# A change to a kernel

A Trainium2 kernel in raw Bass. Each change is traced through the code before it is run; then its result is given, and at the end why.

## The inputs

From the reference program:

~~~python
kernel_name = 'mk_cond_seq_d2_seqx_r4_4ecc62'
~~~

The reference program's inputs, by name, type and shape:

~~~text
x: float32 [16, 256, 256]
cond_1024: float32 [16, 256]
mask_BxS_bf1: bool [16, 256]
L0_cond_w_proj: float32 [512, 256]
L0_cond_b_proj: float32 [512]
L0_cond_rms_weight: float32 [256]
L1_cond_wq: float32 [256, 256]
L1_cond_bq: float32 [256]
L1_cond_wk: float32 [256, 256]
L1_cond_bk: float32 [256]
L1_cond_wv: float32 [256, 256]
L1_cond_bv: float32 [256]
L1_cond_wo: float32 [256, 256]
L1_cond_bo: float32 [256]
L1_cond_ln1_g: float32 [256]
L1_cond_ln1_b: float32 [256]
L1_cond_ada1_w: float32 [256, 512]
L1_cond_ada1_b: float32 [512]
L1_cond_ln2_g: float32 [256]
L1_cond_ln2_b: float32 [256]
L1_cond_ada2_w: float32 [256, 512]
L1_cond_ada2_b: float32 [512]
L1_cond_ff_w1: float32 [256, 1024]
L1_cond_ff_b1: float32 [1024]
L1_cond_ff_w2: float32 [1024, 256]
L1_cond_ff_b2: float32 [256]
~~~

## The kernel

This version passes the check below. Parts that the changes do not touch are left out, as marked.

~~~python
from contextlib import ExitStack
import numpy as np
import concourse.bass as bass
from concourse import mybir
F32 = mybir.dt.float32
F32R = mybir.dt.float32r
U8 = mybir.dt.uint8
ACT = mybir.ActivationFunctionType
ALU = mybir.AluOpType
AX = mybir.AxisListType
P = 128
NB, SEQ, D = 16, 256, 256
NH, HD = 16, 16
FF = 1024
NT = SEQ // P
KD = D // P
MF = FF // P
PAIRS = NH // 2
QUADS = NH // 4
STK = 64
VW = 32
EPS_RMS, EPS_LN, EPS_Q = 1e-6, 1e-5, 1e-5
ROUND = 1.5 * 2.0 ** 23
MASKED = 1e30
V_G, V_B, V_ADA, V_BV, V_F1, V_SPLIT, V_SEL = 0, 4, 8, 16, 18, 26, 27
V_ONE = V_SEL + NB
V_N = V_ONE + 1
R_QK, R_O, R_F, R_N = 0, 2 * D, 3 * D, 4 * D
SETUP_COND = 10
SETUP_WSUM = SETUP_COND + 1
SETUP_WQ = SETUP_WSUM + 2 * KD + 7
SETUP_EMB = SETUP_WQ + 4
SETUP_AFF = SETUP_EMB + 4
SETUP_ALL = SETUP_AFF + 5
PE_CT, PE_SUM, PE_EMB, PE_ADA = 1, 2, 3, 4
def build(nc, x_in, cond, cond_t, mask, wproj_t, rows48, vecs, bias_row, rope, ident_in,
          wqkv_in, wo_in, ada1_in, ada2_in, w1_in, w2_in, out):
    with ExitStack() as ctx:
        def sb(name, shape, dt=F32):
            return ctx.enter_context(nc.sbuf_tensor(name, shape, dt))
        def pb(name, shape):
            return ctx.enter_context(nc.psum_tensor(name, shape, F32))
        def sem(name):
            return ctx.enter_context(nc.semaphore(name))
        X = sb("X", [P, NB * NT, D])
        wqkv = sb("wqkv", [P, 2, KD, 3 * D], F32R)
        wo = sb("wo", [P, 2, KD, D], F32R)
        w2 = sb("w2", [P, 2, MF, D], F32R)
        w1_raw = sb("w1_raw", [P, KD, FF])
        vec = sb("vec", [P, V_N])
        rope_sb = sb("rope_sb", [P, 2, NT, HD])
        ident = sb("ident", [P, P])
        ones_r = sb("ones_r", [P, P], F32R)
        all_ones = sb("all_ones", [P, P])
        brow_r = sb("brow_r", [P, R_N], F32R)
        mask_u8 = sb("mask_u8", [P, NB, NT], U8)
        mask_f = sb("mask_f", [P, NB, NT])
        mask_b = sb("mask_b", [P, NB, NT])
        c_st = sb("c_st", [NB, 4])
        condT = sb("condT", [P, KD, NB])
        cqT = sb("cqT", [P, KD, 48])
        w_st = sb("w_st", [P, 4])
        r16 = sb("r16", [48, 3 * D])
        emb_r = sb("emb_r", [48, 2 * D], F32R)
        sel_b = sb("sel_b", [48, P], F32R)
        aff = sb("aff", [P, 2, 2 * KD, NB])
        aff_s = sb("aff_s", [P, 2, 2 * KD, NB])
        ss = sb("ss", [P, NT])
        ss2 = sb("ss2", [P, NT])
        rin = sb("rin", [P, NT])
        sq_junk = sb("sq_junk", [P, NT, D])
        bn = sb("bn", [P, NT, 6])
        mv = sb("mv", [P, NT, 2])
        var2 = sb("var2", [P, NT])
        rstd = sb("rstd", [P, NT])
# ... lines 76 to 95 left out
        onT = sb("onT", [P, 2, KD, SEQ], F32R)
# ... lines 97 to 105 left out
        wo_raw = rot_flat[:, KD * 3 * D:KD * 4 * D].rearrange("p (k n) -> p k n", k=KD)
        w2_raw = oT[:].rearrange("p u g n -> p (u g n)").rearrange("p (m n) -> p m n", m=MF)
        w1 = tok[:].rearrange("p t a h s -> p (t a h s)").rearrange("p (a k n) -> p a k n", a=2, k=KD)
        g_f = [src.rearrange("p (u m n) -> p u m n", u=2, m=2)[:, u] for src in (
            qk[:].rearrange("p t n -> p (t n)"), rot_flat[:, 2 * NT * D:4 * NT * D]) for u in range(2)]
        g_h, g_l = qst, kst
        yout = rot_flat[:, 0:2 * NT * D].rearrange("p (u t n) -> p u t n", u=2, t=NT)
        s1 = pb("s1", [P, 2, NT, SEQ])
        s2 = pb("s2", [P, 2, NT, SEQ])
        po = pb("po", [P, 2 * SEQ])
        mb = [pb(f"mb{i}", [P, 512]) for i in range(3)]
        ld = {k: sem("ld_" + k) for k in ("wp", "c16", "ident", "ada", "small", "wqkv", "w2", "w1")}
        x_loaded = [sem("x_loaded0"), sem("x_loaded1")]
        zeroed = sem("zeroed")
        dve_setup = sem("dve_setup")
        act_setup = sem("act_setup")
        pool_setup = sem("pool_setup")
        pe_setup = sem("pe_setup")
        squared, rin_s, rin_ready, scaled, x1_ready = (sem(n) for n in ("squared", "rin_s", "rin_ready", "scaled", "x1_ready"))
        bn_s, mv_ready, rstd_s, rstd_ready, xh_ready = (sem(n) for n in ("bn_s", "mv_ready", "rstd_s", "rstd_ready", "xh_ready"))
        sel_ready, ab_done = sem("sel_ready"), sem("ab_done")
        xt_done, h_f, h_hi, hT_ready = (sem(n) for n in ("xt_done", "h_f", "h_hi", "hT_ready"))
        qk_done, rotated, summed, hi_ready, tok_ready = (sem(n) for n in ("qk_done", "rotated", "summed", "hi_ready", "tok_ready"))
        tq_done = [sem("tq_done0"), sem("tq_done1")]
        stk_ready = [sem("stk_ready0"), sem("stk_ready1")]
        s1_done, maxed, mt_done, mrow_ready = (sem(n) for n in ("s1_done", "maxed", "mt_done", "mrow_ready"))
        max_in = [sem("max_in0"), sem("max_in1")]
        s2_done, exped, pv_done, ot_ready = (sem(n) for n in ("s2_done", "exped", "pv_done", "ot_ready"))
        v_done, v_ready, vmask_ready = sem("v_done"), sem("v_ready"), sem("vmask_ready")
        bt_done, rec_ready, on_ready, ont_done, on_f, on_hi, ont_ready = (
            sem(n) for n in ("bt_done", "rec_ready", "on_ready", "ont_done", "on_f", "on_hi", "ont_ready"))
        wo_done, x2_ready = sem("wo_done"), sem("x2_ready")
        bn2_s, mv2_ready, rstd2_s, rstd2_ready, xh2_ready = (sem(n) for n in ("bn2_s", "mv2_ready", "rstd2_s", "rstd2_ready", "xh2_ready"))
        xt2_done, h2_f, h2_hi, h2T_ready, f1_done = (sem(n) for n in ("xt2_done", "h2_f", "h2_hi", "h2T_ready", "f1_done"))
        gelued, g_hi, g_ready, f2_done, y_ready = (sem(n) for n in ("gelued", "g_hi", "g_ready", "f2_done", "y_ready"))
        stored = [sem("stored0"), sem("stored1")]
        def ff_bank(m):
            return (s1, s2)[m // 4][:, m // 2 % 2, m % 2, :]
        def wait(eng, s, value):
            if not isinstance(value, int) or value > 0:
                eng.wait_ge(s, value)
        def pipeline(eng, iteration):
            for b in range(-3, 2):
                iteration(b, b % 2, b // 2)
            with eng.Fori(0, (NB - 5) // 2) as i:
                for u in range(2):
                    iteration(i * 2 + (2 + u), u, i + 1)
            for b in range(2 + (NB - 5) // 2 * 2, NB):
                iteration(b, b % 2, b // 2)
        def live(b):
            return not isinstance(b, int) or 0 <= b < NB
        def first(b):
            return isinstance(b, int) and b == -3
        def last(b):
            return isinstance(b, int) and b == NB - 1
        def feed_forward(eng, iteration):
            for n in range(1, 4):
                iteration(n, n % 2, n // 2)
            with eng.Fori(0, (NB - 5) // 2) as i:
                for u in range(2):
                    iteration(i * 2 + (4 + u), u, i + 2)
            for n in range(4 + (NB - 5) // 2 * 2, NB + 1):
                iteration(n, n % 2, n // 2)
        block = ctx.enter_context(nc.Block())
        def by(s, per, n):
            return lambda batch: (s, batch * per + n)
        USES = [(0, 1, by(stk_ready[1], 4, 1)), (1, 1, by(stk_ready[1], 4, 2)),
# ... lines 173 to 184 left out
        def bank(k):
            return mb[USES[k][0]]
# ... lines 187 to 197 left out
        def _(sp):
            sp.dma_start(c16, cond).then_inc(ld["c16"], 16)
            sp.dma_start(wp, wproj_t.rearrange("(k p) n -> p k n", p=P)).then_inc(ld["wp"], 16)
            sp.dma_start(ident[:], ident_in).then_inc(ld["ident"], 16)
            sp.dma_start(condT[:], cond_t.rearrange("(k p) n -> p k n", p=P)).then_inc(ld["ada"], 16)
            for n, a in enumerate((ada1_in, ada2_in)):
                sp.dma_start(ada_sb[n], a.rearrange("(k p) n -> p k n", p=P)).then_inc(ld["ada"], 16)
            sp.dma_start(r16[:], rows48).then_inc(ld["small"], 16)
            sp.dma_start(vec[:], vecs).then_inc(ld["small"], 16)
            sp.dma_start(rope_sb[:], rope).then_inc(ld["small"], 16)
            sp.dma_start(mask_u8[:], mask).then_inc(ld["small"], 16)
            sp.wait_ge(zeroed, 1)
            sp.dma_start(brow[0:1, :], bias_row).then_inc(ld["small"], 16)
            sp.dma_start(brow[32:33, :], bias_row).then_inc(ld["small"], 16)
            def load_x(b, par):
                sp.dma_start(X[:, bass.ds(b * NT, NT), :],
                             x_in[bass.ds(b * SEQ, SEQ), :].rearrange("(t p) n -> p t n", p=P)).then_inc(x_loaded[par], 16)
            load_x(0, 0)
            sp.dma_start(wqkv_raw, wqkv_in.rearrange("(k p) n -> p k n", p=P)).then_inc(ld["wqkv"], 16)
            load_x(1, 1)
            sp.dma_start(wo_raw, wo_in.rearrange("(k p) n -> p k n", p=P)).then_inc(ld["wqkv"], 16)
            sp.dma_start(w2_raw, w2_in.rearrange("(m p) n -> p m n", p=P)).then_inc(ld["w2"], 16)
            for b in (2, 3):
                sp.wait_ge(x_loaded[b % 2], 16)
                load_x(b, b % 2)
            sp.dma_start(w1_raw[:], w1_in.rearrange("(k p) n -> p k n", p=P)).then_inc(ld["w1"], 16)
            def maxima_to_stacks(par, u):
                for j in range(2):
                    sp.dma_start(qst[STK * j:STK * j + 1, par, 4 * u:4 * u + 4, :].bitcast(F32),
                                 mrow[32 * u + 4 * j:32 * u + 4 * j + 4, :].bitcast(F32)).then_inc(max_in[u], 16)
            def iteration(b, par, hb):
                if live(b):
                    wait(sp, mrow_ready, 2 * b + 2)
                    maxima_to_stacks(par, 1)
                if live(b) and live(b + 4):
                    wait(sp, x_loaded[par], (hb + 2) * 16)
                    load_x(b + 4, par)
                if live(b + 1):
                    wait(sp, mrow_ready, 2 * b + 3)
                    maxima_to_stacks(1 - par, 0)
            pipeline(sp, iteration)
            def store(n, par, hn):
                if live(n - 1):
                    wait(sp, y_ready, n)
                    sp.dma_start(out[bass.ds((n - 1) * SEQ, SEQ), :].rearrange("(t p) n -> p t n", p=P),
                                 yout[:, 1 - par]).then_inc(stored[1 - par], 16)
            feed_forward(sp, store)
            for s in stored:
                sp.wait_ge(s, 16 * NB // 2)
        @block.gpsimd
        def _(pool):
# ... lines 249 to 257 left out
            g.memset(val[:], 0.0).then_inc(zeroed, 1)
            pool.wait_ge(zeroed, 9)
            g.memset(tok[:, :, 0, :, 1:2].bitcast(F32), 1.0).then_inc(zeroed, 1)
            g.memset(tok[:, :, 1, :, 0:1].bitcast(F32), 1.0).then_inc(zeroed, 1)
            pool.wait_ge(zeroed, 11)
            def on_lower(n):
                if live(n):
                    wait(pool, on_hi, n + 1)
                    g.tensor_tensor(onT[:, 1], onf[:], onT[:, 0].bitcast(F32), ALU.subtract).then_inc(ont_ready, 1)
            def iteration(b, par, hb):
                f, s, l = b + 2, b + 1, b + 3
                def inverse_rms():
                    if live(l):
                        wait(pool, squared, l + 1)
                        g.tensor_tensor(ss2[:], ss[:], eps_rms[:], ALU.add).then_inc(rin_s, 1)
                        wait(pool, rin_s, l + 1)
                        wait(pool, scaled, l)
                        g.tensor_tensor(rin[:], ss2[:], neg_half[:, 0:NT], ALU.pow).then_inc(rin_ready, 1)
                if live(l):
                    wait(pool, ab_done, l)
                    g.tensor_copy(sel_b[:], vec[0:48, bass.ds(l + V_SEL, 1)].to_broadcast([48, P])).then_inc(sel_ready, 1)
                if isinstance(b, int) and b < 0:
                    inverse_rms()
                if live(f):
                    wait(pool, h_hi, f + 1)
                    g.tensor_tensor(hT[:, par, 1], hf[:], hT[:, par, 0].bitcast(F32), ALU.subtract).then_inc(hT_ready, 1)
                if not isinstance(b, int) or b >= 0:
                    inverse_rms()
                def add(t):
                    if live(f):
                        wait(pool, rotated, 2 * f + t + 1)
                        wait(pool, hi_ready, 2 * (f - 1) + t + 1)
                        g.tensor_tensor(qk[:, t, :], rot[:, t, 0, :], rot[:, t, 1, :], ALU.add).then_inc(summed, 1)
                if live(s):
                    wait(pool, pv_done, 4 * b)
                    for t in range(NT):
                        m = g.tensor_copy(val[:, 1 - par, t, :, HD:HD + 1],
                                          mask_f[:, bass.ds(s, 1), t:t + 1].to_broadcast([P, NH, 1]))
                    m.then_inc(vmask_ready, 1)
                add(0)
                add(1)
                if first(b):
                    for n, (w, raw) in enumerate(((wqkv[:], wqkv_raw), (wo[:], wo_raw), (w2[:], w2_raw))):
                        pool.wait_ge(act_setup, n + 1)
                        g.tensor_tensor(w[:, 1], raw, w[:, 0].bitcast(F32), ALU.subtract).then_inc(pool_setup, 1)
                def lower(t):
                    if live(f):
                        wait(pool, hi_ready, 2 * f + t + 1)
                        slots = tok[:, t].rearrange("p a h (s e) -> p a h s e", e=HD)
                        src = qk[:, t, :].rearrange("p (a h e) -> p a h e", a=2, e=HD)
                        g.tensor_tensor(slots[:, 0, :, 3, :], src[:, 0], slots[:, 0, :, 1, :].bitcast(F32), ALU.subtract)
                        g.tensor_tensor(slots[:, 1, :, 2, :], src[:, 1], slots[:, 1, :, 1, :].bitcast(F32), ALU.subtract)
                        g.tensor_copy(slots[:, 1, :, 0, 1:2],
                                      mask_b[:, bass.ds(f, 1), t:t + 1].to_broadcast([P, NH, 1])).then_inc(tok_ready, 1)
                lower(0)
                if live(l):
                    wait(pool, mv_ready, l + 1)
                    g.tensor_tensor(var2[:], mv[:, :, 1], eps_ln[:], ALU.add).then_inc(rstd_s, 1)
                    wait(pool, rstd_s, l + 1)
                    wait(pool, xh_ready, l)
                    g.tensor_tensor(rstd[:], var2[:], neg_half[:], ALU.pow).then_inc(rstd_ready, 1)
                lower(1)
                if last(b):
                    rstd2(0)
                    pool.wait_ge(act_setup, 4)
                    g.tensor_tensor(w1[:, 1], w1_raw[:], w1[:, 0].bitcast(F32), ALU.subtract).then_inc(pool_setup, 1)
                    h2_lower(0, 0)
                on_lower(b - 1)
            pool.wait_ge(ld["small"], 16 * 6)
            def rstd2(n):
                if live(n):
                    wait(pool, mv2_ready, n + 1)
                    g.tensor_tensor(var2[:], mv[:, :, 1], eps_ln[:], ALU.add).then_inc(rstd2_s, 1)
                    wait(pool, rstd2_s, n + 1)
                    wait(pool, xh2_ready, n)
                    g.tensor_tensor(rstd[:], var2[:], neg_half[:], ALU.pow).then_inc(rstd2_ready, 1)
            def h2_lower(n, par):
                if live(n):
                    wait(pool, h2_hi, n + 1)
                    g.tensor_tensor(hT[:, par, 1], hf[:], hT[:, par, 0].bitcast(F32), ALU.subtract).then_inc(h2T_ready, 1)
            def g_lower(n, par, i):
                if live(n):
                    wait(pool, g_hi, 4 * n + i + 1)
                    m = slice(2 * i, 2 * i + 2)
                    g.tensor_tensor(g_l[:, par, m, :], g_f[i], g_h[:, par, m, :].bitcast(F32), ALU.subtract).then_inc(g_ready, 1)
            def ff_iteration(n, par, hn):
                rstd2(n + 1)
                g_lower(n, par, 0)
                g_lower(n, par, 1)
                h2_lower(n + 1, 1 - par)
                g_lower(n, par, 2)
                g_lower(n, par, 3)
            pipeline(pool, iteration)
            rstd2(1)
            g_lower(0, 0, 0)
            h2_lower(1, 1)
            g_lower(0, 0, 1)
            on_lower(NB - 1)
            g_lower(0, 0, 2)
            g_lower(0, 0, 3)
            feed_forward(pool, ff_iteration)
        @block.scalar
        def _(act):
            def exp(b, p):
                if live(b):
                    wait(act, s2_done, 8 * b + p + 1)
                    if p % 2 == 0:
                        wait(act, pv_done, 4 * b + p // 2 - 1)
                    nc.scalar.activation(prob[:, (p // 2) % 2, 2 * (p % 2):2 * (p % 2) + 2].rearrange("p j t n -> p (j t n)"),
                                         s2[:].rearrange("p j t n -> p (j t n)"), ACT.Exp,
                                         scale=1.0 / float(np.sqrt(HD))).then_inc(exped, 1)
            def mix_out(b, par, g):
                if live(b):
                    wait(act, pv_done, 4 * b + g + 1)
                    wait(act, bt_done, 2 * (b - 1))
                    nc.scalar.copy(oT[:, par, g, :], po[:, 0:SEQ]).then_inc(ot_ready, 1)
            def stack(n, par, u, w):
                if live(n):
                    t, keys = w // 2, w % 2
                    src = bank((U_STK0, U_STK1)[u][w])[:].rearrange("p (i n) -> p i n", i=4)
                    wait(act, tq_done[u], 4 * n + w + 1)
                    wait(act, s2_done, 8 * (n - 2) + 4 * (u + 1))
                    nc.scalar.copy((qst, kst)[keys][:, par, 4 * u:4 * u + 4, t * P:(t + 1) * P], src).then_inc(stk_ready[u], 1)
            def hi(f, t):
                if live(f):
# ... lines 383 to 387 left out
                    nc.scalar.copy(slots[:, 1, :, 1:4:2, :],
                                   src[:, 1].to_broadcast([P, NH, 2, HD])).then_inc(hi_ready, 1)
            def mix_affine(n):
                if live(n):
                    wait(act, ont_done, n + 1)
                    wait(act, ont_ready, n)
                    for k in range(KD):
                        a = nc.scalar.activation(onf[:, k, :], bank(U_ONT)[:, k * SEQ:(k + 1) * SEQ], ACT.Identity,
                                                 bias=vec[:, V_BV + k:V_BV + k + 1])
                    a.then_inc(on_f, 1)
# ... lines 398 to 405 left out
            def gelu(n, i):
                if live(n):
                    wait(act, f1_done, 4 * n + i + 1)
                    wait(act, g_ready, 4 * (n - 1) + i + 1)
                    for u in range(2):
                        m = 2 * i + u
                        a = nc.scalar.activation(g_f[i][:, u, :], ff_bank(m), ACT.Gelu, bias=vec[:, V_F1 + m:V_F1 + m + 1])
                    a.then_inc(gelued, 1)
            def ff_iteration(n, par, hn):
                gelu(n, 0)
                gelu(n, 1)
                affine2(n + 1, mb[1])
                gelu(n, 2)
                gelu(n, 3)
            def iteration(b, par, hb):
                f, s, l = b + 2, b + 1, b + 3
                if isinstance(b, int) and b == 0:
                    act.wait_ge(pool_setup, 3)
                exp(b, 0)
                mix_out(b - 1, 1 - par, 3)
                stack(s, 1 - par, 1, 0)
                stack(s, 1 - par, 1, 1)
                exp(b, 1)
                stack(s, 1 - par, 1, 2)
                stack(s, 1 - par, 1, 3)
                if live(l):
                    wait(act, x_loaded[1 - par], (hb + 2 + par) * 16)
                    wait(act, rin_ready, l)
                    for t in range(NT):
                        q = nc.scalar.activation(sq_junk[:, t, :], X[:, bass.ds(l * NT + t, 1), :].rearrange("p o n -> p (o n)"),
                                                 ACT.Square, scale=1.0 / float(np.sqrt(D)), accum_out=ss[:, t:t + 1])
                    q.then_inc(squared, 1)
                if first(b):
                    act.wait_ge(ld["wqkv"], 32)
                    nc.scalar.copy(wqkv[:, 0], wqkv_raw).then_inc(act_setup, 1)
                    nc.scalar.copy(wo[:, 0], wo_raw).then_inc(act_setup, 1)
                    act.wait_ge(ld["w2"], 16)
                    nc.scalar.copy(w2[:, 0], w2_raw).then_inc(act_setup, 1)
                    act.wait_ge(dve_setup, SETUP_AFF)
                exp(b, 2)
                if last(b):
                    affine2(0, x2_bank0)
                exp(b, 3)
                mix_out(b, par, 0)
                hi(f, 0)
                exp(b, 4)
                hi(f, 1)
                exp(b, 5)
                mix_affine(b - 1)
                mix_out(b, par, 1)
                stack(f, par, 0, 0)
                stack(f, par, 0, 1)
                exp(b, 6)
                stack(f, par, 0, 2)
                stack(f, par, 0, 3)
                exp(b, 7)
                mix_out(b, par, 2)
                if last(b + 1):
                    act.wait_ge(ld["w1"], 16)
                    act.wait_ge(tq_done[1], 4 * NB)
                    nc.scalar.copy(w1[:, 0], w1_raw[:]).then_inc(act_setup, 1)
                if last(b):
                    act.wait_ge(summed, 2 * NB)
                    act.wait_ge(tok_ready, 2 * NB)
                if live(l):
                    wait(act, xt_done, l + 1)
                    wait(act, hT_ready, l)
                    for k in range(KD):
                        a = nc.scalar.activation(hf[:, k, :], bank(U_XT)[:, k * SEQ:(k + 1) * SEQ], ACT.Identity,
                                                 bias=aff[:, 1, k, bass.ds(l, 1)], scale=aff[:, 0, k, bass.ds(l, 1)])
                    a.then_inc(h_f, 1)
# ... lines 477 to 486 left out
        def _(dve):
            v = nc.vector
            count = [0]
            def step(ins):
                count[0] += 1
                ins.then_inc(dve_setup, 1)
                dve.wait_ge(dve_setup, count[0])
# ... lines 494 to 507 left out
            assert count[0] == SETUP_WSUM
            dve.wait_ge(pe_setup, PE_CT)
            dve.wait_ge(zeroed, 3)
            for k in range(KD):
                for o in (0, 32):
                    step(v.tensor_copy(cqT[:, k, o:o + NB], mb[0][:, k * NB:(k + 1) * NB]))
            dve.wait_ge(pe_setup, PE_SUM)
            step(v.tensor_scalar(w_st[:, 1:2], mb[1][:, 0:1], 1.0 / (2 * D * D), EPS_Q, ALU.mult, ALU.max))
            step(v.reciprocal(w_st[:, 2:3], w_st[:, 1:2]))
# ... lines 517 to 522 left out
            dve.wait_ge(ld["small"], 16 * 6)
            dve.wait_ge(pe_setup, PE_EMB)
            step(v.tensor_tensor(emb, mb[2][0:48, :], r16[:, 0:2 * D], ALU.add))
            step(v.scalar_tensor_tensor(out=emb[:, 0:D], in0=emb[:, 0:D], scalar=1.0, in1=r16[:, 2 * D:3 * D],
# ... lines 527 to 530 left out
            assert count[0] == SETUP_EMB
            dve.wait_ge(pe_setup, PE_ADA)
            def column(c, n):
                return vec[:, c:c + n].rearrange("p (m o) -> p m o", o=1).to_broadcast([P, n, NB])
# ... lines 535 to 550 left out
            def maxima(s, p):
                if live(s):
                    u, i = p // 4, p % 4
                    wait(dve, s1_done, 8 * s + p + 1)
                    if i == 0:
                        wait(dve, mt_done, 2 * (s - 1) + u + 1)
                    dst = nmax[:, u].rearrange("p t (j i) -> p j t i", i=4)
                    v.tensor_reduce(dst[:, 8 * u:8 * u + 2, :, i:i + 1], s1[:], AX.X, ALU.max, negate=True).then_inc(maxed, 1)
            def maxima_row(n, u):
                if live(n):
                    wait(dve, mt_done, 2 * n + u + 1)
                    wait(dve, max_in[u], 32 * n)
                    v.tensor_copy(mrow[32 * u:32 * u + 8, :], bank((U_MT0, U_MT1)[u])[32 * u:32 * u + 8, 0:SEQ]).then_inc(mrow_ready, 1)
            def rotate(f, t):
                if live(f):
                    src = bank(U_QK[t])[:].rearrange("p (h e) -> p h e", e=HD)
                    swap = bank(U_QK[t])[:].rearrange("p (h i two) -> p h i two", i=HD // 2, two=2)[:, :, :, ::-1]
                    wait(dve, qk_done, 2 * f + t + 1)
                    wait(dve, summed, 2 * (f - 1) + t + 1)
                    v.tensor_tensor(rot[:, t, 0, :].rearrange("p (h e) -> p h e", e=HD), src,
                                    rope_sb[:, 0, t:t + 1, :].to_broadcast([P, 2 * NH, HD]), ALU.mult)
                    v.tensor_tensor(rot[:, t, 1, :].rearrange("p (h i two) -> p h i two", i=HD // 2, two=2), swap,
                                    rope_sb[:, 1, t:t + 1, :].rearrange("p o (i two) -> p o i two", two=2)
                                    .to_broadcast([P, 2 * NH, HD // 2, 2]), ALU.mult).then_inc(rotated, 1)
            def normalise(n, t):
                if live(n):
                    src = bank(U_BT[t])[:].rearrange("p (h e) -> p h e", e=VW)
                    wait(dve, bt_done, 2 * n + t + 1)
                    v.reciprocal(rec[:, t, :], src[:, :, HD]).then_inc(rec_ready, 1)
                    wait(dve, rec_ready, 2 * n + t + 1)
                    wait(dve, ont_done, n)
                    v.tensor_tensor(on[:, t, :].rearrange("p (h e) -> p h e", e=HD), src[:, :, 0:HD],
                                    rec[:, t, :].rearrange("p (h o) -> p h o", o=1).to_broadcast([P, NH, HD]),
                                    ALU.mult).then_inc(on_ready, 1)
            def on_upper(n):
                if live(n):
                    wait(dve, on_f, n + 1)
                    wait(dve, wo_done, n)
                    v.tensor_copy(onT[:, 0], onf[:]).then_inc(on_hi, 1)
            def residual(n):
                if live(n):
                    wait(dve, wo_done, n + 1)
                    x2 = X[:, bass.ds(n * NT, NT), :]
                    v.tensor_tensor(x2, bank(U_WO)[:].rearrange("p (t n) -> p t n", t=NT), x2, ALU.add).then_inc(x2_ready, 1)
            def iteration(b, par, hb):
                f, s, l = b + 2, b + 1, b + 3
                if live(f):
                    wait(dve, h_f, f + 1)
                    wait(dve, v_done, f - 1)
                    v.tensor_copy(hT[:, par, 0], hf[:]).then_inc(h_hi, 1)
                maxima(s, 0)
                if last(b):
                    norm2(0)
                residual(b - 2)
                maxima(s, 1)
                maxima_row(b, 1)
                maxima(s, 2)
                ab = bank(U_AB)[:].rearrange("p (ab o n) -> p ab o n", ab=2, o=1)
                if live(l):
                    wait(dve, rin_ready, l + 1)
                    wait(dve, ab_done, l + 1)
                    for t in range(NT):
                        x1 = X[:, bass.ds(l * NT + t, 1), :]
                        a = v.scalar_tensor_tensor(out=x1, in0=x1, scalar=rin[:, t:t + 1], in1=ab[:, 0],
                                                   op0=ALU.mult, op1=ALU.mult)
                    a.then_inc(scaled, 1)
                    wait(dve, scaled, l + 1)
                    x1 = X[:, bass.ds(l * NT, NT), :]
                    v.tensor_tensor(x1, x1, ab[:, 1].to_broadcast([P, NT, D]), ALU.add).then_inc(x1_ready, 1)
                rotate(f, 0)
                maxima(s, 3)
                normalise(b - 1, 0)
                if last(b):
                    h2_upper(0, 0)
                rotate(f, 1)
                maxima(s, 4)
                normalise(b - 1, 1)
                maxima_row(s, 0)
                if live(s):
                    wait(dve, v_done, s + 1)
                    wait(dve, pv_done, 4 * b)
                    for t in range(NT):
                        a = v.tensor_scalar(val[:, 1 - par, t, :, 0:HD],
                                            bank(U_V)[:, t * D:(t + 1) * D].rearrange("p (h e) -> p h e", e=HD),
                                            mask_f[:, bass.ds(s, 1), t], None, ALU.mult)
                    a.then_inc(v_ready, 1)
                if live(l):
                    wait(dve, x1_ready, l + 1)
                    v.tensor_copy(wait_pad[:], ident[:, 0:1])
                    for t in range(NT):
                        a = v.bn_stats(bn[:, t, :], X[:, bass.ds(l * NT + t, 1), :].rearrange("p o n -> p (o n)"))
                    a.then_inc(bn_s, 1)
                    wait(dve, bn_s, l + 1)
                    v.tensor_copy(wait_pad[:], ident[:, 0:1])
                    for t in range(NT):
                        a = v.bn_aggr(mv[:, t, :], bn[:, t, :])
                    a.then_inc(mv_ready, 1)
                maxima(s, 5)
                on_upper(b - 1)
                maxima(s, 6)
                if live(l):
                    wait(dve, rstd_ready, l + 1)
                    wait(dve, xt_done, l)
                    for t in range(NT):
                        a = v.tensor_scalar(xh[:, t, :], X[:, bass.ds(l * NT + t, 1), :].rearrange("p o n -> p (o n)"),
                                            mv[:, t, 0:1], rstd[:, t:t + 1], ALU.subtract, ALU.mult)
                    a.then_inc(xh_ready, 1)
                if first(b):
                    setup_rest()
                maxima(s, 7)
            def h2_upper(n, par):
                if live(n):
                    wait(dve, h2_f, n + 1)
                    wait(dve, f1_done, 4 * (n - 1))
                    v.tensor_copy(hT[:, par, 0], hf[:]).then_inc(h2_hi, 1)
            def norm2(n):
                if live(n):
# ... lines 668 to 670 left out
                    wait(dve, bn2_s, n + 1)
                    v.tensor_copy(wait_pad[:], ident[:, 0:1])
                    for t in range(NT):
                        a = v.bn_aggr(mv[:, t, :], bn[:, t, :])
# ... lines 675 to 677 left out
                    for t in range(NT):
                        a = v.tensor_scalar(xh[:, t, :], X[:, bass.ds(n * NT + t, 1), :].rearrange("p o n -> p (o n)"),
                                            mv[:, t, 0:1], rstd[:, t:t + 1], ALU.subtract, ALU.mult)
                    a.then_inc(xh2_ready, 1)
            def g_upper(n, par, i):
                if live(n):
                    if i == 0:
                        wait(dve, f2_done, n - 1)
                    wait(dve, gelued, 4 * n + i + 1)
                    v.tensor_copy(g_h[:, par, 2 * i:2 * i + 2, :], g_f[i]).then_inc(g_hi, 1)
            def ff_iteration(n, par, hn):
                norm2(n + 1)
                g_upper(n, par, 0)
                g_upper(n, par, 1)
                h2_upper(n + 1, 1 - par)
                g_upper(n, par, 2)
                g_upper(n, par, 3)
                if live(n - 1):
                    wait(dve, f2_done, n)
                    wait(dve, stored[1 - par], (hn - 1 + par) * 16)
                    v.tensor_tensor(yout[:, 1 - par], mb[2 * (1 - par)][:].rearrange("p (t n) -> p t n", t=NT),
                                    X[:, bass.ds((n - 1) * NT, NT), :], ALU.add).then_inc(y_ready, 1)
            pipeline(dve, iteration)
            norm2(1)
            residual(NB - 2)
            normalise(NB - 1, 0)
            normalise(NB - 1, 1)
            dve.wait_ge(s2_done, 8 * NB)
            g_upper(0, 0, 0)
            h2_upper(1, 1)
            g_upper(0, 0, 1)
            on_upper(NB - 1)
# ... lines 710 to 715 left out
        def _(pe):
            def mm(o, lhs, rhs, start=True, stop=True):
                return nc.tensor.matmul(o, lhs, rhs, start=start, stop=stop, skip_group_check=True)
            def mm3(o, lhs, rhs, start=True, stop=True):
                mm(o, lhs[0], rhs[0], start, False)
                mm(o, lhs[0], rhs[1], False, False)
                return mm(o, lhs[1], rhs[0], False, stop)
            pe.wait_ge(ld["ident"], 16)
            pe.wait_ge(dve_setup, SETUP_COND)
            for k in range(KD):
                a = nc.tensor.transpose(mb[0][:, k * NB:(k + 1) * NB], cq16[:, k * P:(k + 1) * P], ident[0:NB, 0:NB])
            a.then_inc(pe_setup, 1)
            pe.wait_ge(zeroed, 3)
            pe.wait_ge(dve_setup, SETUP_WSUM)
            mm(mb[1][:, 0:1], all_ones[:], w_st[:, 0:1]).then_inc(pe_setup, 1)
            pe.wait_ge(ld["ada"], 48)
            for n in range(2):
                if n == 1:
                    pe.wait_ge(dve_setup, SETUP_WQ)
                    for k in range(KD):
                        a = mm(mb[2][0:48, :], cqT[:, k, :], wpq[:, k, :], k == 0, k == KD - 1)
                    a.then_inc(pe_setup, 1)
                for m in range(4):
                    c = (m // KD * 2 + n) * KD + m % KD
                    for k in range(KD):
                        a = mm(po[:, c * NB:(c + 1) * NB], ada_sb[n][:, k, m * P:(m + 1) * P],
                               condT[:, k, :], k == 0, k == KD - 1)
            a.then_inc(pe_setup, 1)
            pe.wait_ge(dve_setup, SETUP_EMB)
            def scores(b, par, p):
                if live(b):
                    if p % 4 == 0:
                        wait(pe, max_in[p // 4], 32 * (b + 1))
                    wait(pe, exped, 8 * b + p)
                    for t in range(NT):
                        for j in range(2):
                            r = slice(STK * j, STK * (j + 1))
                            a = mm(s2[:, j, t, :], kst[r, par, p, t * P:(t + 1) * P], qst[r, par, p, :])
                    a.then_inc(s2_done, 1)
            def scores_for_max(s, par, p):
                if live(s):
                    if p % 4 == 0:
                        wait(pe, stk_ready[p // 4], 4 * (s + 1))
                    wait(pe, maxed, 8 * s + p)
                    for t in range(NT):
                        for j in range(2):
                            r = slice(STK * j, STK * (j + 1))
                            a = mm(s1[:, j, t, :], qst[r, par, p, t * P:(t + 1) * P], kst[r, par, p, :])
                    a.then_inc(s1_done, 1)
            def mix(b, par, g):
                if live(b):
                    wait(pe, exped, 8 * b + 2 * g + 2)
                    if g == 0:
                        wait(pe, v_ready, b + 1)
                        wait(pe, vmask_ready, b + 1)
                    wait(pe, ot_ready, 4 * b + g)
                    for t in range(NT):
                        for j in range(4):
                            a = mm(po[VW * j:VW * (j + 1), 0:SEQ], val[:, par, t, 4 * g + j, :], prob[:, g % 2, j, t, :],
                                   t == 0, t == NT - 1)
                    a.then_inc(pv_done, 1)
            def stack(b, n, u, w):
                if live(n):
                    t, keys, k = w // 2, w % 2, (U_STK0, U_STK1)[u][w]
                    if u == 0 and keys == 0:
                        wait(pe, tok_ready, 2 * n + t + 1)
                    bank_free(pe, b, k)
                    src = tok[:, t, keys].rearrange("p (i j) s -> p i (j s)", j=2).bitcast(F32)
                    for i in range(4):
                        a = nc.tensor.transpose(bank(k)[:, i * P:(i + 1) * P], src[:, 4 * u + i, :], ident[:])
                    a.then_inc(tq_done[u], 1)
            def maxima_t(b, n, u):
                if live(n):
                    k = (U_MT0, U_MT1)[u]
                    wait(pe, maxed, 8 * n + 4 * (u + 1))
                    bank_free(pe, b, k)
                    for t in range(NT):
                        a = nc.tensor.transpose(bank(k)[:, t * P:(t + 1) * P], nmax[:, u, t, :], ident[:])
                    a.then_inc(mt_done, 1)
            def project_qk(b, f, par, t):
                if live(f):
                    if isinstance(f, int) and f == 0:
                        pe.wait_ge(dve_setup, SETUP_ALL)
                        pe.wait_ge(pool_setup, 2)
                    if t == 0:
                        wait(pe, hT_ready, f + 1)
                    bank_free(pe, b, U_QK[t])
                    for k in range(KD):
                        mm3(bank(U_QK[t])[:], [hT[:, par, a, k, t * P:(t + 1) * P] for a in (0, 1)],
                            [wqkv[:, a, k, 0:2 * D] for a in (0, 1)], k == 0, False)
                    mm(bank(U_QK[t])[:], ones_r[:], brow_r[:, R_QK:R_QK + 2 * D], False, True).then_inc(qk_done, 1)
            def project_v(b, s, par):
                if live(s):
                    bank_free(pe, b, U_V)
                    for t in range(NT):
                        for k in range(KD):
                            a = mm3(bank(U_V)[:, t * D:(t + 1) * D], [hT[:, par, a, k, t * P:(t + 1) * P] for a in (0, 1)],
                                    [wqkv[:, a, k, 2 * D:3 * D] for a in (0, 1)], k == 0, k == KD - 1)
                    a.then_inc(v_done, 1)
            def mix_back(b, n, par, t):
                if live(n):
                    wait(pe, ot_ready, 4 * n + 4)
                    bank_free(pe, b, U_BT[t])
                    for g in range(QUADS):
                        a = nc.tensor.transpose(bank(U_BT[t])[:, g * P:(g + 1) * P], oT[:, par, g, t * P:(t + 1) * P], ident[:])
                    a.then_inc(bt_done, 1)
            def mix_t(b, n):
                if live(n):
                    wait(pe, on_ready, 2 * n + 2)
                    bank_free(pe, b, U_ONT)
                    for k in range(KD):
                        for t in range(NT):
                            a = nc.tensor.transpose(bank(U_ONT)[:, k * SEQ + t * P:k * SEQ + (t + 1) * P],
                                                    on[:, t, k * P:(k + 1) * P], ident[:])
                    a.then_inc(ont_done, 1)
            def project_out(b, n):
                if live(n):
                    wait(pe, ont_ready, n + 1)
                    bank_free(pe, b, U_WO)
                    for t in range(NT):
                        o = bank(U_WO)[:, t * D:(t + 1) * D]
                        for k in range(KD):
                            mm3(o, [onT[:, a, k, t * P:(t + 1) * P] for a in (0, 1)], [wo[:, a, k, :] for a in (0, 1)],
                                k == 0, False)
                        a = mm(o, ones_r[:], brow_r[:, R_O:R_O + D], False, True)
                    a.then_inc(wo_done, 1)
            def rows_ab(b, l):
                if live(l):
                    wait(pe, sel_ready, l + 1)
                    bank_free(pe, b, U_AB)
                    mm(bank(U_AB)[:], sel_b[:], emb_r[:]).then_inc(ab_done, 1)
            def x_t(b, l):
                if live(l):
                    wait(pe, xh_ready, l + 1)
                    bank_free(pe, b, U_XT)
                    for k in range(KD):
                        for t in range(NT):
                            a = nc.tensor.transpose(bank(U_XT)[:, k * SEQ + t * P:k * SEQ + (t + 1) * P],
                                                    xh[:, t, k * P:(k + 1) * P], ident[:])
                    a.then_inc(xt_done, 1)
            def iteration(b, par, hb):
                f, s, l, odd = b + 2, b + 1, b + 3, 1 - par
                def attend(p):
                    scores(b, par, p)
                    scores_for_max(s, odd, p)
                    if p == 0:
                        mix(b - 1, odd, 3)
                    elif p % 2 == 0:
                        mix(b, par, p // 2 - 1)
                    if last(b) and p >= 5 and p < 7:
                        pe.wait_ge(pool_setup, 4)
                        ff1(0, 0, p - 5)
                attend(0)
                stack(b, s, 1, 0)
                stack(b, s, 1, 1)
                attend(1)
                stack(b, s, 1, 2)
                stack(b, s, 1, 3)
                maxima_t(b, b, 1)
                if last(b):
                    x2_t(0, x2_bank0)
                attend(2)
                rows_ab(b, l)
                project_qk(b, f, par, 0)
                mix_back(b, b - 1, odd, 0)
                attend(3)
                project_qk(b, f, par, 1)
                mix_back(b, b - 1, odd, 1)
                attend(4)
                maxima_t(b, s, 0)
                project_v(b, s, odd)
                attend(5)
                mix_t(b, b - 1)
                stack(b, f, 0, 0)
                stack(b, f, 0, 1)
                attend(6)
                stack(b, f, 0, 2)
                stack(b, f, 0, 3)
                attend(7)
                project_out(b, b - 1)
                x_t(b, l)
            def x2_t(n, dst):
                if live(n):
                    wait(pe, xh2_ready, n + 1)
                    wait(pe, h2_f, n)
                    for k in range(KD):
# ... lines 902 to 905 left out
            def ff1(n, par, i):
                if live(n):
                    if i == 0:
                        wait(pe, h2T_ready, n + 1)
                    wait(pe, gelued, 4 * (n - 1) + i + 1)
                    for m in (2 * i, 2 * i + 1):
                        for k in range(KD):
                            a = mm3(ff_bank(m), [w1[:, a, k, m * P:(m + 1) * P] for a in (0, 1)],
                                    [hT[:, par, a, k, :] for a in (0, 1)], k == 0, k == KD - 1)
                    a.then_inc(f1_done, 1)
            def ff2(n, par, t, half):
                if live(n):
                    if t == 0:
                        wait(pe, g_ready, 4 * n + 2 * half + 2)
                        if half == 0:
                            wait(pe, y_ready, n - 1)
                    o = mb[2 * par][:, t * D:(t + 1) * D]
                    for m in range(4 * half, 4 * half + 4):
                        mm3(o, [g[:, par, m, t * P:(t + 1) * P] for g in (g_h, g_l)], [w2[:, a, m, :] for a in (0, 1)],
                            m == 0, False)
                    if half:
                        a = mm(o, ones_r[:], brow_r[:, R_F:R_F + D], False, True)
                        if t:
                            a.then_inc(f2_done, 1)
            def ff_iteration(n, par, hn):
                for i in range(4):
                    ff1(n, par, i)
                    if isinstance(n, int) and n == 1:
                        if i == 0:
                            project_out(NB, NB - 1)
                        elif i == 2:
                            pe.wait_ge(x2_ready, NB)
                    ff2(n - 1, 1 - par, i // 2, i % 2)
                    if i == 1:
                        x2_t(n + 1, mb[1])
            pipeline(pe, iteration)
# ... lines 942 to 949 left out
def kernel(**inputs):
# ... lines 951 to 953 left out
    def columns(v):
        return v.reshape(-1, P).T
# ... lines 956 to 992 left out
    for name, v in ins.items():
        arrays[f"in_{name}"] = v = np.ascontiguousarray(v)
        args.append(nc.dram_tensor(f"in_{name}", v.shape, mybir.dt.from_np(v.dtype), kind="ExternalInput").ap())
    args.append(nc.dram_tensor("out_0", (NB * SEQ, D), F32, kind="ExternalOutput").ap())
# ... lines 997 to 1000 left out
~~~

## The check

Each version is built for the chip and then run in the instruction-level simulator with its race detector on. The run must end, and the outputs must be finite and agree with the reference within bounds. A version can fail by a data race, a semaphore race, a deadlock, NaN or inf, wrong values, a read of memory that it has not written, or a refusal by the build. The simulator fills memory that was never written with NaN and refuses most reads of bytes that still belong to an earlier tile. The race detector takes semaphore waits and drains, with what follows from them, as order. Queue order serves between TensorE's matmuls and transposes, except in the row-tile case below; on another engine it does not order a compute instruction's write after an earlier compute instruction's read, whatever the distance. It also counts as data races, when nothing orders them, two engines on one PSUM bank and 32-partition quadrant, reads included; two matmuls from different row tiles of one tiling mode into one bank and quadrant; and two Pool instructions in which different Q7 cores both read or both write the same 16 partitions, the cores being counted from each operand's start partition. A wait on an engine's compute instruction covers its earlier compute instructions. Most reads of SBUF or PSUM bytes last written under another tensor's name are refused, padding included.

## Change 1, to the kernel above

~~~diff
--- before.py
+++ after.py
@@ -32,7 +32,7 @@
 SETUP_EMB = SETUP_WQ + 4
 SETUP_AFF = SETUP_EMB + 4
 SETUP_ALL = SETUP_AFF + 5
-PE_CT, PE_SUM, PE_EMB, PE_ADA = 1, 2, 3, 4
+PE_CT, PE_SUM, PE_EMB, PE_ADA, PE_BIAS = 1, 2, 3, 4, 5
 def build(nc, x_in, cond, cond_t, mask, wproj_t, rows48, vecs, bias_row, rope, ident_in,
           wqkv_in, wo_in, ada1_in, ada2_in, w1_in, w2_in, out):
     with ExitStack() as ctx:
@@ -53,6 +53,7 @@
         ones_r = sb("ones_r", [P, P], F32R)
         all_ones = sb("all_ones", [P, P])
         brow_r = sb("brow_r", [P, R_N], F32R)
+        bias_sb = sb("bias_sb", [P, 2, D])
         mask_u8 = sb("mask_u8", [P, NB, NT], U8)
         mask_f = sb("mask_f", [P, NB, NT])
         mask_b = sb("mask_b", [P, NB, NT])
@@ -120,6 +121,7 @@
         dve_setup = sem("dve_setup")
         act_setup = sem("act_setup")
         pool_setup = sem("pool_setup")
+        bias_ready, bo_added, b2_added = sem("bias_ready"), sem("bo_added"), sem("b2_added")
         pe_setup = sem("pe_setup")
         squared, rin_s, rin_ready, scaled, x1_ready = (sem(n) for n in ("squared", "rin_s", "rin_ready", "scaled", "x1_ready"))
         bn_s, mv_ready, rstd_s, rstd_ready, xh_ready = (sem(n) for n in ("bn_s", "mv_ready", "rstd_s", "rstd_ready", "xh_ready"))
@@ -276,12 +278,22 @@
                 if live(l):
                     wait(pool, ab_done, l)
                     g.tensor_copy(sel_b[:], vec[0:48, bass.ds(l + V_SEL, 1)].to_broadcast([48, P])).then_inc(sel_ready, 1)
-                if isinstance(b, int) and b < 0:
+                if first(b):
                     inverse_rms()
                 if live(f):
                     wait(pool, h_hi, f + 1)
                     g.tensor_tensor(hT[:, par, 1], hf[:], hT[:, par, 0].bitcast(F32), ALU.subtract).then_inc(hT_ready, 1)
-                if not isinstance(b, int) or b >= 0:
+                def add_bo():
+                    if live(f):
+                        if isinstance(f, int) and f == 0:
+                            pool.wait_ge(bias_ready, 1)
+                        wait(pool, xh_ready, f + 1)
+                        x1 = X[:, bass.ds(f * NT, NT), :]
+                        g.tensor_tensor(x1, x1, bias_sb[:, 0:1, :].to_broadcast([P, NT, D]), ALU.add).then_inc(bo_added, 1)
+                early = isinstance(b, int) and b < 0
+                if not early:
+                    add_bo()
+                if not first(b):
                     inverse_rms()
                 def add(t):
                     if live(f):
@@ -317,6 +329,8 @@
                     wait(pool, xh_ready, l)
                     g.tensor_tensor(rstd[:], var2[:], neg_half[:], ALU.pow).then_inc(rstd_ready, 1)
                 lower(1)
+                if early:
+                    add_bo()
                 if last(b):
                     rstd2(0)
                     pool.wait_ge(act_setup, 4)
@@ -340,6 +354,11 @@
                     wait(pool, g_hi, 4 * n + i + 1)
                     m = slice(2 * i, 2 * i + 2)
                     g.tensor_tensor(g_l[:, par, m, :], g_f[i], g_h[:, par, m, :].bitcast(F32), ALU.subtract).then_inc(g_ready, 1)
+            def add_b2(n):
+                if live(n):
+                    wait(pool, xh2_ready, n + 1)
+                    x2 = X[:, bass.ds(n * NT, NT), :]
+                    g.tensor_tensor(x2, x2, bias_sb[:, 1:2, :].to_broadcast([P, NT, D]), ALU.add).then_inc(b2_added, 1)
             def ff_iteration(n, par, hn):
                 rstd2(n + 1)
                 g_lower(n, par, 0)
@@ -347,6 +366,7 @@
                 h2_lower(n + 1, 1 - par)
                 g_lower(n, par, 2)
                 g_lower(n, par, 3)
+                add_b2(n)
             pipeline(pool, iteration)
             rstd2(1)
             g_lower(0, 0, 0)
@@ -355,6 +375,7 @@
             on_lower(NB - 1)
             g_lower(0, 0, 2)
             g_lower(0, 0, 3)
+            add_b2(0)
             feed_forward(pool, ff_iteration)
         @block.scalar
         def _(act):
@@ -590,6 +611,7 @@
             def residual(n):
                 if live(n):
                     wait(dve, wo_done, n + 1)
+                    wait(dve, bo_added, n + 1)
                     x2 = X[:, bass.ds(n * NT, NT), :]
                     v.tensor_tensor(x2, bank(U_WO)[:].rearrange("p (t n) -> p t n", t=NT), x2, ALU.add).then_inc(x2_ready, 1)
             def iteration(b, par, hb):
@@ -617,12 +639,27 @@
                     wait(dve, scaled, l + 1)
                     x1 = X[:, bass.ds(l * NT, NT), :]
                     v.tensor_tensor(x1, x1, ab[:, 1].to_broadcast([P, NT, D]), ALU.add).then_inc(x1_ready, 1)
+                if isinstance(f, int) and f == 0:
+                    dve.wait_ge(pe_setup, PE_BIAS)
+                    v.tensor_copy(bias_sb[:].rearrange("p a n -> p (a n)"),
+                                  s1[:, 0].rearrange("p t n -> p (t n)")).then_inc(bias_ready, 1)
                 rotate(f, 0)
                 maxima(s, 3)
                 normalise(b - 1, 0)
                 if last(b):
                     h2_upper(0, 0)
                 rotate(f, 1)
+                if live(l):
+                    wait(dve, x1_ready, l + 1)
+                    v.tensor_copy(wait_pad[:], ident[:, 0:1])
+                    for t in range(NT):
+                        a = v.bn_stats(bn[:, t, :], X[:, bass.ds(l * NT + t, 1), :].rearrange("p o n -> p (o n)"))
+                    a.then_inc(bn_s, 1)
+                    wait(dve, bn_s, l + 1)
+                    v.tensor_copy(wait_pad[:], ident[:, 0:1])
+                    for t in range(NT):
+                        a = v.bn_aggr(mv[:, t, :], bn[:, t, :])
+                    a.then_inc(mv_ready, 1)
                 maxima(s, 4)
                 normalise(b - 1, 1)
                 maxima_row(s, 0)
@@ -634,17 +671,6 @@
                                             bank(U_V)[:, t * D:(t + 1) * D].rearrange("p (h e) -> p h e", e=HD),
                                             mask_f[:, bass.ds(s, 1), t], None, ALU.mult)
                     a.then_inc(v_ready, 1)
-                if live(l):
-                    wait(dve, x1_ready, l + 1)
-                    v.tensor_copy(wait_pad[:], ident[:, 0:1])
-                    for t in range(NT):
-                        a = v.bn_stats(bn[:, t, :], X[:, bass.ds(l * NT + t, 1), :].rearrange("p o n -> p (o n)"))
-                    a.then_inc(bn_s, 1)
-                    wait(dve, bn_s, l + 1)
-                    v.tensor_copy(wait_pad[:], ident[:, 0:1])
-                    for t in range(NT):
-                        a = v.bn_aggr(mv[:, t, :], bn[:, t, :])
-                    a.then_inc(mv_ready, 1)
                 maxima(s, 5)
                 on_upper(b - 1)
                 maxima(s, 6)
@@ -694,6 +720,7 @@
                 g_upper(n, par, 3)
                 if live(n - 1):
                     wait(dve, f2_done, n)
+                    wait(dve, b2_added, n)
                     wait(dve, stored[1 - par], (hn - 1 + par) * 16)
                     v.tensor_tensor(yout[:, 1 - par], mb[2 * (1 - par)][:].rearrange("p (t n) -> p t n", t=NT),
                                     X[:, bass.ds((n - 1) * NT, NT), :], ALU.add).then_inc(y_ready, 1)
@@ -754,6 +781,8 @@
                     a.then_inc(s2_done, 1)
             def scores_for_max(s, par, p):
                 if live(s):
+                    if isinstance(s, int) and s == 0 and p == 0:
+                        pe.wait_ge(bias_ready, 1)
                     if p % 4 == 0:
                         wait(pe, stk_ready[p // 4], 4 * (s + 1))
                     wait(pe, maxed, 8 * s + p)
@@ -794,8 +823,9 @@
                     a.then_inc(mt_done, 1)
             def project_qk(b, f, par, t):
                 if live(f):
-                    if isinstance(f, int) and f == 0:
+                    if isinstance(f, int) and f == 0 and t == 0:
                         pe.wait_ge(dve_setup, SETUP_ALL)
+                        mm(s1[:, 0].rearrange("p t n -> p (t n)"), ones_r[:], brow_r[:, R_O:R_N]).then_inc(pe_setup, 1)
                         pe.wait_ge(pool_setup, 2)
                     if t == 0:
                         wait(pe, hT_ready, f + 1)
@@ -835,9 +865,8 @@
                     for t in range(NT):
                         o = bank(U_WO)[:, t * D:(t + 1) * D]
                         for k in range(KD):
-                            mm3(o, [onT[:, a, k, t * P:(t + 1) * P] for a in (0, 1)], [wo[:, a, k, :] for a in (0, 1)],
-                                k == 0, False)
-                        a = mm(o, ones_r[:], brow_r[:, R_O:R_O + D], False, True)
+                            a = mm3(o, [onT[:, a, k, t * P:(t + 1) * P] for a in (0, 1)], [wo[:, a, k, :] for a in (0, 1)],
+                                    k == 0, k == KD - 1)
                     a.then_inc(wo_done, 1)
             def rows_ab(b, l):
                 if live(l):
@@ -921,12 +950,10 @@
                             wait(pe, y_ready, n - 1)
                     o = mb[2 * par][:, t * D:(t + 1) * D]
                     for m in range(4 * half, 4 * half + 4):
-                        mm3(o, [g[:, par, m, t * P:(t + 1) * P] for g in (g_h, g_l)], [w2[:, a, m, :] for a in (0, 1)],
-                            m == 0, False)
-                    if half:
-                        a = mm(o, ones_r[:], brow_r[:, R_F:R_F + D], False, True)
-                        if t:
-                            a.then_inc(f2_done, 1)
+                        a = mm3(o, [g[:, par, m, t * P:(t + 1) * P] for g in (g_h, g_l)], [w2[:, a, m, :] for a in (0, 1)],
+                                m == 0, m == MF - 1)
+                    if half and t:
+                        a.then_inc(f2_done, 1)
             def ff_iteration(n, par, hn):
                 for i in range(4):
                     ff1(n, par, i)
~~~

### Trace

Step 1. Hunks in order.
- `PE_BIAS = 5` extends the `pe_setup` values.
- New SBUF tensor `bias_sb` [P, 2, D]; new semaphores `bias_ready`, `bo_added`, `b2_added`.
- Pool: `inverse_rms` runs before the `hT` subtraction only at b = -3. New `add_bo` on X[f] comes after the `hT` subtraction for b >= 0, and after `lower(1)` for b < 0.
- Pool: new `add_b2(n)` at the end of `ff_iteration`, and once for batch 0.
- DVE: `residual` waits `bo_added`; the bias copy from `s1[:, 0]` is added; the `bn_stats`/`bn_aggr` block moves from after the `val` write to after `rotate(f, 1)`; the `yout` add waits `b2_added`.
- PE: `scores_for_max(0, ., 0)` waits `bias_ready`; a bias matmul goes into `s1[:, 0]`; setup waits run only at t == 0; bias matmuls leave `project_out` and `ff2`.

Step 2. The bias matmul. `mm(s1[:, 0]..., ones_r[:], brow_r[:, R_O:R_N])`: R_O = 512 and R_N = 1024, so N = 512 fp32 = 2048 bytes. `s1` is [P,2,2,256], two banks, and `s1[:, 0]` is exactly the first. Columns 0:256 are the R_O range and 256:512 the R_F range, matching `bias_sb[:, 0]` and `[:, 1]`. The operands sit behind `pe.wait_ge(dve_setup, SETUP_ALL)`, as they did before their former first use. `start=True` overwrites the bank. The operand pair is the one that the removed matmuls used, so the split parts sum alike.

Step 3. Does `pe_setup` reach 5 exactly there? The increments are the transposes, the sum, the embedding at n == 1 and the ADA end: 4. The matmul gives 5. All come from TensorE, whose matmuls complete in order. DVE's `PE_ADA` wait lies in setup before SETUP_ALL, hence before the fifth increment. No ambiguity.

Step 4. Can the copy and the matmul block one another? At b = -2, f = 0, l = 1. PE passes `rows_ab(-2, 1)` (`sel_ready` 2 from the top of Pool's iteration), then SETUP_ALL from `setup_rest` in DVE iteration -3, then issues the bias matmul before `pool_setup` 2. DVE first finishes x1 of batch 1 (`rin_ready` 2, `ab_done` 2), then waits 5. Both are supplied if Pool delivers `rin_ready` 2, examined in step 5. PE's later `bias_ready` wait is in iteration -1, s = 0, after DVE's copy in iteration -2. That wait also orders the reuse of the `s1` bank. DVE's `maxima(0, 0)` comes later on its queue. `bank_free` and `setup_rest` are not fully shown; no guess is made about them.

Step 5. The moved `inverse_rms`. At b = -2 Pool now waits `h_hi` 1 first. DVE gives that at the top of iteration -2 after `h_f` 1, which ACT produces at the end of iteration -3 from `xt_done` 1, from `xh_ready` 1. `rin_ready` 1 came early in Pool iteration -3. Then `squared` 2 comes from ACT iteration -2, needing `rin_ready` 1. At b = -1 Pool waits `h_hi` 2, from `h_f` 2, from ACT's end of iteration -2, from `xt_done` 2 and `hT_ready` 1. PE's iteration -2 needs `tok_ready` 1 and 2, both issued before Pool's `add_bo`. No cycle through `rin_ready` 3.

Step 6. `add_bo` at b = -2 waits `bias_ready` 1 and `xh_ready` 1. Both are earlier than anything that depends on Pool's iteration -1. At b = -1 it waits `xh_ready` 2, which needs `rstd_ready` 2, given between `lower(0)` and `lower(1)` of iteration -2. At middle b = 6, f = 8, it waits `xh_ready` 9, made in DVE iteration 5. At b = 13, f = 15, it waits 16, made in iteration 12. At b = 14 and 15 f is not live. The total is 16.

Step 7. Accesses to X[f]. Earlier ones are the DMA load, ACT's Square, DVE's two x1 writes, `bn_stats` and the `xh` read. The wait on `xh_ready` f+1 covers the DVE ones; DVE had waited `rin_ready`, Pool `squared`, ACT `x_loaded`. The next access, `residual(n)`, has `wait(dve, bo_added, n + 1)`. In iteration b it needs b-1, incremented in Pool iteration b-4. `xh` and its statistics see X without bo, as before, because the add follows them. The arithmetic x1 + bo + attention matches the former sum.

Step 8. Does the moved `bn` block lose an order? The block formerly sat behind `v_done` s+1, `pv_done` 4b and more maxima waits. `bn_aggr` writes `mv`, read by DVE's `xh` of l-1 and by Pool's `var2`. Queue order does not cover the DVE read. The iteration opens with `wait(dve, h_f, f + 1)`, f+1 = l; `h_f` l follows `xt_done` l, which follows PE's `xh_ready` l. So the read is covered. Pool's read precedes `rstd_ready` l, waited on in the prior iteration. `bn` itself was read by `bn_aggr`, whose `mv_ready` Pool waited on before that `rstd_ready`; covered too. X is read after `x1_ready` l+1. `bn_s` and `mv_ready` counts keep one per batch. The `val` write keeps its own waits.

Step 9. Could the earlier block starve anyone? It waits only on DVE's own `x1_ready` and `bn_s`. Pool's `mv_ready` wait is met sooner. `norm2` is partly unseen, and its order with Pool is not altered by the move.

Step 10. `add_b2(0)` waits `xh2_ready` 1 from `norm2(0)` in the last pipeline iteration. `ff_iteration(n)`, n = 1..15, waits n+1, from DVE's `norm2(n)` in iteration n-1 (or before the loop for n = 1). n = 16 is not live. DVE at n = 1 waits `b2_added` 1, at n = 9 waits 9, at n = 16 waits 16; Pool issues `add_b2(n-1)` after g and h2 parts that DVE supplied in iteration n-1. No circle. The residual write precedes `norm2`'s `xh` on DVE, so `xh2_ready` orders it; `yout` reads X after `b2_added`. `bias_sb` is safe by the earlier `bias_ready` wait on Pool's own queue.

Step 11. PE accumulation. In `project_out` k = 0 starts and k = 1's third matmul stops, and `a` is assigned from `mm3`. The t = 1 start clears bits of the finished t = 0 columns only, without clearing data. `ff2` runs t = 0 half 0, half 1, then t = 1; `m == 0` starts once, m = 7 stops. `f2_done` attaches at half 1, t 1. The counts are unchanged. The t == 0 guard on setup waits leaves t = 1 behind the same queue's waits.

Step 12. Legality and space. Pool operands X and `bias_sb` are SBUF; the PSUM read is on DVE with an SBUF output. Broadcast [P, NT, D] fits X's slice. Semaphores: 79 named plus 3 = 82 of the 256 on the core, of which some are reserved. SBUF: printed tensors give 93528 bytes per partition; sizes inferred for the unprinted ones from their uses (three 16384 for tok, qst, kst, 16384 prob, and so on) give roughly 113900, and 2048 more makes about 209500 against about 212,800. The declarations in lines 76 to 95 are left out, so the total cannot be formed exactly.

Step 13. Weighing. No fault follows from the printed lines. The riskiest access is Pool's in-place write of X between `xh` and `residual`, closed by `wait(pool, xh_ready, f + 1)` and `wait(dve, bo_added, n + 1)`. The next is the moved `mv` write, closed by `wait(dve, h_f, f + 1)`. The remaining doubt is the SBUF total and the hidden helpers. The forecast is that the version passes.

Verdict before the run: it passes the check (chance of passing: 87 in 100).

### Result

The version passed the check.

## Why change 1 passed

A near version deadlocked:

~~~text
DeadlockException: Deadlock detected!
simulate(): machine quiescent with 27 timeline(s) still parked — deadlock:
  core 0 I-1971: parked on SemWait { wait: SyncWait { sync_type: semaphore, id: 120, ant_name: Some("rin_ready"), wait_mode: sem_ge_imm, wait_value: Some(2), wait_reg: None }, receive_overhead_ns: 11 }
  core 0 I-273: parked on SemWait { wait: SyncWait { sync_type: semaphore, id: 114, ant_name: Some("bias_ready"), wait_mode: sem_ge_imm, wait_value: Some(1), wait_reg: None }, receive_overhead_ns: 8 }
[cut]
~~~

From that version to this one:

~~~diff
--- before.py
+++ after.py
@@ -284,10 +284,14 @@
                     wait(pool, h_hi, f + 1)
                     g.tensor_tensor(hT[:, par, 1], hf[:], hT[:, par, 0].bitcast(F32), ALU.subtract).then_inc(hT_ready, 1)
-                if live(f):
-                    if isinstance(f, int) and f == 0:
-                        pool.wait_ge(bias_ready, 1)
-                    wait(pool, xh_ready, f + 1)
-                    x1 = X[:, bass.ds(f * NT, NT), :]
-                    g.tensor_tensor(x1, x1, bias_sb[:, 0:1, :].to_broadcast([P, NT, D]), ALU.add).then_inc(bo_added, 1)
+                def add_bo():
+                    if live(f):
+                        if isinstance(f, int) and f == 0:
+                            pool.wait_ge(bias_ready, 1)
+                        wait(pool, xh_ready, f + 1)
+                        x1 = X[:, bass.ds(f * NT, NT), :]
+                        g.tensor_tensor(x1, x1, bias_sb[:, 0:1, :].to_broadcast([P, NT, D]), ALU.add).then_inc(bo_added, 1)
+                early = isinstance(b, int) and b < 0
+                if not early:
+                    add_bo()
                 if not first(b):
                     inverse_rms()
@@ -326,4 +330,6 @@
                     g.tensor_tensor(rstd[:], var2[:], neg_half[:], ALU.pow).then_inc(rstd_ready, 1)
                 lower(1)
+                if early:
+                    add_bo()
                 if last(b):
                     rstd2(0)
~~~

The easiest break was Pool's iteration b = -2. There `add_bo` for f = 0 waits `bias_ready` 1. DVE gives that only after its x1 block for l = 1, which starts with `wait(dve, rin_ready, l + 1)`, value 2. Pool's `inverse_rms` supplies `rin_ready` 2 in the same iteration b = -2.

The near version issued the bo add before `inverse_rms`. Pool then waited for `bias_ready` 1 while DVE waited for `rin_ready` 2. The message shows those two waits: I-1971 on `rin_ready` 2 and I-273 on `bias_ready` 1. It names no engines; the code places the first on DVE and the second most likely on Pool, though PE has the same wait in `scores_for_max`.

Here `early` is true for b < 0, so `if not early:` skips the first place and `add_bo()` runs after `lower(1)`. `rin_ready` 2 is then issued first. DVE reaches `dve.wait_ge(pe_setup, PE_BIAS)`, which the matmul into `s1[:, 0]` meets before PE waits on `bias_ready`.

The deciding rule comes from the code: each engine takes its own waits in program order, so an increment placed behind a wait that depends on it never comes. X stays ordered by `wait(pool, xh_ready, f + 1)` and `wait(dve, bo_added, n + 1)`.

On a chip. No chip run of this version is shown, and a pass in the simulator leaves that open.

The trace in hindsight. Steps 4 and 5 decided it: step 4 made the bias handshake depend on `rin_ready` 2, and step 5 traced Pool's moved `inverse_rms`. Neither step says outright that `rin_ready` 2 precedes `add_bo` in iteration -2; only the placement in step 1 does.

Step 11 is false in "clears bits of the finished t = 0 columns only": a start matmul clears the bits of the whole 2 KiB bank in the quadrants written, all 512 columns. The conclusion stands, since t = 0 is complete and data is kept.

Step 4 leaned on the hidden `setup_rest` and `bank_free`, and step 12 guessed the unprinted sizes. The pass settles that the kernel fits and that the hidden helpers cause no failure in the simulator. The 79 + 3 semaphores and 93528 bytes recount correctly.

To carry over. When a one-time setup handshake is added inside a software pipeline, walk the prologue iterations and check that no engine waits on it ahead of an increment that the handshake's producer needs first.
